# A change to a kernel

A Trainium2 kernel in raw Bass. Each change is traced through the code before it is run; then its result is given, and at the end why.

## The kernel

This version passes the check below. Parts that the changes do not touch are left out, as marked.

~~~python
from contextlib import ExitStack
import concourse.bass as bass
from concourse import mybir
ALU = mybir.AluOpType
ACT = mybir.ActivationFunctionType
AX = mybir.AxisListType
F32 = mybir.dt.float32
BF16 = mybir.dt.bfloat16
I32 = mybir.dt.int32
BIG = 1e30
NEG_SLOPE = 0.2
EPS = 1e-5
class Zone:
    def __init__(self, whole, at=0):
        self.whole, self.at = whole, at
    def take(self, shape, dt=F32):
        cols = 1
# ... lines 18 to 20 left out
        part = self.whole[:, self.at:self.at + words]
# ... lines 22 to 25 left out
        part = part[:, 0:cols]
# ... lines 27 to 34 left out
        self.owner, self.sem = owner, sem
# ... lines 36 to 41 left out
        self.sem, value = sem, 1
# ... lines 43 to 45 left out
def gnn_kernel(nc, a, out):
    N, D = a["x"].shape
    E = a["src"].shape[0]
    LANES = 128
    NT = -(-N // LANES)
    LAST = N - (NT - 1) * LANES
    PAD = NT * LANES
# ... lines 53 to 57 left out
    FC = FF // 128
# ... lines 59 to 66 left out
    ET = -(-E // 128)
    EBLK = -(-ET // 128)
# ... lines 69 to 71 left out
    GS = 16
    HS = GS // 2
    GROUPS = -(-TSTEPS // GS)
    ST = GROUPS * GS
    HALVES = GROUPS * 2
    RING = 5
    SB = -(-ST // 128)
    SPAD = SB * 128
    THALF = ST // 2
# ... lines 81 to 85 left out
    assert GROUPS <= HBATCHES <= 2 * GROUPS
    NODES_AT, LABELS_AT, JOINS_AT = NT + 4, NT + 8, NT + 14
    assert HBATCHES <= 2 * NODES_AT and JOINS_AT + 1 < GROUPS
    PAIR = 2
    WINDOWS = N // PAIR + 1
    ASTEPS = ET + WINDOWS - 1
# ... lines 92 to 97 stand in the diff
    ACOLS = PAIR * ASTEPS
    CH = 512
# ... lines 100 to 106 stand in the diff
        def sem(name):
            return ctx.enter_context(nc.semaphore(name))
        def dram(name, shape, dt=F32):
            return nc.dram_tensor(name, shape, dt).ap()
        ps = [ctx.enter_context(nc.psum_tensor(f"ps{i}", [128, 512], F32)) for i in range(8)]
        turned_in = (ps[0], ps[7])
        product_in = ((ps[1], ps[2], ps[5]), (ps[3], ps[4], ps[6]))
        kv_d = dram("kv_d", [PAD, 2 * D])
        labels_d = dram("labels_d", [SPAD, 128], BF16)
        parts_d = dram("parts_d", [128 * ST, F0])
# ... lines 117 to 123 stand in the diff
        W2_ = D + 2 * H2
        state_d = dram("state_att2", [EDGES + 1, W2_])
        carry_d = dram("carry_att2", [PAD + LANES, W2_])
        X = sb("X", [128, NT, D])
        R = sb("R", [128, NT, D])
# ... lines 129 to 134 left out
        part = Zone(zone)
        ring = part.take([RING, HS * 2 * D])
        labels = [part.take([GS * 128], BF16) for b in range(2)]
# ... lines 138 to 160 left out
        part = Zone(T1_ends)
# ... lines 162 to 165 left out
        part = Zone(zone)
# ... lines 167 to 174 left out
        part = Zone(spread[0])
        step_valid = part.take([THALF])
        part = Zone(hot.rearrange("p s n -> p (s n)"))
# ... lines 178 to 180 left out
        part = Zone(zone)
# ... lines 182 to 187 left out
        part = Zone(zone, RING * HS * 2 * D)
# ... lines 189 to 193 left out
        part = Zone(parts_out[0].rearrange("p s w -> p (s w)"))
        total_sum = part.take([1 + SPAD])
        part = Zone(zone, hist_at)
# ... lines 197 to 200 left out
        part = Zone(zone, hist_at)
# ... lines 202 to 206 left out
        part = Zone(zone)
# ... lines 208 to 211 left out
        step_lo = part.take([ASTEPS], BF16)
        step_col = part.take([ASTEPS], BF16)
        iota_lo_rep = part.take([128, AK], BF16)
        iota_col_rep = part.take([HID, AK], BF16)
        src_hot = [part.take([128, AK], BF16) for b in range(2)]
        col_hot = [part.take([HID, AK], BF16) for b in range(2)]
        pair_plane = part.take([EBLK, 128], BF16)
# ... lines 219 to 225 stand in the diff
        merged = [part.take([CH]) for b in range(2)]
        summed = zone[:, 0:NT * D].rearrange("p (t d) -> p t d", d=D)
        part = Zone(zone)
        finals = part.take([2 * NT * W2_])
        final_state, final_carry = finals[:, 0:NT * W2_], finals[:, NT * W2_:]
        run = [finals[:, b * (J + 1) * W2_:(b + 1) * (J + 1) * W2_] for b in range(2)]
# ... lines 232 to 259 left out
        iota_i = sb("iota_i", [128, 128], I32)
        odd_i = sb("odd_i", [128, 128], I32)
        node_i = sb("node_i", [128, NT], I32)
        part_id_i = sb("part_id_i", [128, 1], I32)
        iota_f = sb("iota_f", [128, 128])
        iota1_f = sb("iota1_f", [128, 128])
        part_id = sb("part_id", [128, 1])
        minus_id1 = sb("minus_id1", [128, 1])
        ident = sb("ident", [128, 128])
        expand = sb("expand", [H0, 128])
        ones = sb("ones", [128, 128])
        zeros = sb("zeros", [128, 624])
        ones_b = sb("ones_b", [128, 1], BF16)
# ... lines 273 to 275 left out
        node_f = sb("node_f", [128, NT])
        tiles_past = sb("tiles_past", [128, NT])
        smaller = sb("smaller", [128, 128], BF16)
        within = sb("within", [128, NT])
        edge_ends = sb("edge_ends", [128, NT + 1])
        edge_starts = sb("edge_starts", [128, NT])
        degree = sb("degree", [128, NT])
# ... lines 283 to 289 stand in the diff
        neutral0 = sb("neutral0", [128, F0 + H0])
        neutral2 = sb("neutral2", [128, W2_])
        lane_cols = sb("lane_cols", [128, 8])
        carry_to_i = sb("carry_to_i", [128, 1], I32)
# ... lines 294 to 298 left out
        outdeg = sb("outdeg", [128, NT])
        row_ok = sb("row_ok", [128, 1])
        xT = [sb(f"xT{b}", [128, 128]) for b in range(2)]
        hT = sb("hT", [128, FC * 128])
        hT2 = sb("hT2", [128, FC * 128])
        hidden = (hT[:, :], hT2[:, :])
        hb = sb("hb", [128, FC, 128])
# ... lines 306 to 312 stand in the diff
        b1 = sb("b1", [128, FC])
        pw = sb("pw", [128, FC])
        rows_in = {n: sb("row_" + n, [128, D]) for n in
# ... lines 316 to 343 left out
        halves = (range(0, -(-NT // 2)), range(-(-NT // 2), NT))
# ... lines 345 to 354 left out
        neutral_written = sem("neutral_written")
        lanes_loaded, types_loaded = sem("lanes_loaded"), sem("types_loaded")
        hr_scattered = [sem(f"hr_scattered{b}") for b in range(2)]
        hr_entered, score_ends_loaded = sem("hr_entered"), sem("score_ends_loaded")
        dve_done = sem("dve_done")
        stored_out = sem("stored_out")
# ... lines 361 to 367 stand in the diff
        TS = {n: Signals(n, sem) for n in ("proj", "ffn", "typed", "gcn")}
        norms = ("ln1", "ln2", "x0", "x1", "x2", "x3")
        turns = {"var": norms, "sd": norms, "ln": ("ln1", "ln2"), "x": ("x0", "x1", "x2", "x3"),
                 "deg": ("deg0", "deg1"), "sqrt": ("deg0", "deg1"), "fd": ("0", "1"), "fe": ("0", "1"),
                 "end": ("steps", "MprevT", "md", "EG", "CTx", "carry"), "flip": ("m", "MM", "EG", "C")}
# ... lines 373 to 382 left out
        def view(ap, spec, **kw):
            return ap.rearrange(spec, **kw)
# ... lines 385 to 397 left out
        def _(sp):
# ... lines 399 to 432 left out
            def labels_of(g):
# ... lines 434 to 436 left out
                sp.dma_start(labels[b], view(labels_d[g * GS:(g + 1) * GS, :], "s e -> (s e)").partition_broadcast(128)).then_inc(FS[f"labels{b}"], 16)
            def label_rows_of(g):
# ... lines 439 to 441 left out
                sp.dma_start(label_rows[b],
                             labels_d[g * GS:(g + 1) * GS, :].unsqueeze(1).to_broadcast([GS, H0, 128])).then_inc(FS[f"rows{b}"], 16)
            for g in range(2):
                labels_of(g)
                label_rows_of(g)
            sp.wait_ge(consts_ready, 1)
# ... lines 448 to 453 stand in the diff
            sp.dma_start(view(hre_d[0:EDGES, :], "(p r c) w -> p r (c w)", p=128, r=pieces),
                         zeros[:, 0:EL * H2 // pieces].unsqueeze(1).to_broadcast([128, pieces, EL * H2 // pieces])).then_inc(neutral_written, 16)
            parts_rows = view(parts_d, "(p s) w -> p s w", p=128)
# ... lines 457 to 465 left out
            sp.dma_start(view(joins0, "p (t w) -> p t w", w=F0 + H0), view(joins_d[0:PAD, :], "(t p) w -> p t w", p=128)).then_inc(JS["loaded"], 16)
# ... lines 467 to 473 left out
            def edge_state_stores():
# ... lines 475 to 481 left out
                sp.dma_start(view(final_carry, "p (t w) -> p t w", w=w), view(carry_d[0:PAD, :], "(t p) w -> p t w", p=128)).then_inc(S["carries_landed"], 16)
            def adjacency_stores():
                pieces = -(-ASTEPS // STAGED)
                for g in range(pieces):
                    steps = min(STAGED, ASTEPS - g * STAGED)
                    sp.wait_ge(AS["evicted"], (g * STAGED + steps) // PER_BANK)
                    ch, at = g * STAGED * PAIR // CH, g * STAGED * PAIR % CH
                    to = adj_last_d if ch == NCH - 1 else adj_d[ch]
                    sp.dma_start(to[:, :, at:at + PAIR * steps], staged[g % 2][:, :, 0:PAIR * steps]).then_inc(AS[f"stored{g % 2}"], 16)
                for b in range(2):
                    sp.wait_ge(AS[f"stored{b}"], 16 * ((pieces + 1 - b) // 2))
            def sum_stores(k):
                S, done_chunks = SS, k * NCH
                def load(n):
                    w = min(CH, ACOLS - n * CH)
                    source = adj_last_d if n == NCH - 1 else adj_d[n]
                    sp.dma_start(adj[n % 2][:, :, 0:w], source).then_inc(S[f"chunk{n % 2}"], 16)
# ... lines 499 to 512 stand in the diff
            for b in range(2):
                sp.wait_ge(hr_scattered[b], 16 * ((NT + 1 - b) // 2))
# ... lines 515 to 519 left out
            sp.dma_start(out[(NT - 1) * 128:N, :], X[0:LAST, NT - 1, :]).then_inc(stored_out, 16)
            sp.wait_ge(stored_out, 32)
        @block.gpsimd
        def _(pool):
            full = EBLK - 1
            for tile in (*here, *prev):
                last = nc.gpsimd.iota(tile[:, full, :], pattern=[[0, 128]], base=N, channel_multiplier=0)
            last.then_inc(PS["filled"], 1)
            nc.gpsimd.iota(iota_i[:, :], pattern=[[1, 128]], base=0, channel_multiplier=0)
            nc.gpsimd.iota(part_id_i[:, :], pattern=[[0, 1]], base=0, channel_multiplier=1).then_inc(iotas_ready, 1)
# ... lines 530 to 542 left out
            pool.wait_ge(PV.sem, PV["planes_read"] + 1)
            for s in range(TSTEPS):
                h, at = divmod(s, HS)
                if at == 0 and h >= RING:
                    pool.wait_ge(FS["summed"], len(UNITS) * (h - RING + 1))
                nc.gpsimd.indirect_dma_start(out=ring_slots[:, h % RING, at, :], out_offset=None, in_=kv_d,
                                             in_offset=bass.IndirectOffsetOnAxis(ap=edge_src_i[:, s:s + 1], axis=0)).then_inc(FS[f"landed{h % RING}"], 16)
            pool.wait_ge(PV.sem, PV["end rows"])
            for b in range(2):
                pool.wait_ge(FS[f"stored{b}"], 16 * HALVES // 2)
            pool.wait_ge(FS["summed"], len(UNITS) * HALVES)
            for c in range(SB):
                nc.gpsimd.indirect_dma_start(out=end_rows[:, c, :], out_offset=None, in_=parts_d,
                                             in_offset=bass.IndirectOffsetOnAxis(ap=end_row_i[:, c:c + 1], axis=0)).then_inc(JS["ends_landed"], 16)
# ... lines 557 to 574 stand in the diff
                with pool.Fori(1, EHALF + 1) as use:
                    for b in range(2):
                        pool.wait_ge(*table_written)
                        pool.wait_ge(S[f"index{b}"], use)
                        pool.wait_ge(S[f"free{b}"], use)
                        for j in range(J):
                            nc.gpsimd.indirect_dma_start(out=gathered[b][:, j * w:(j + 1) * w], out_offset=None, in_=table,
                                                         in_offset=bass.IndirectOffsetOnAxis(ap=index_cols[b][:, j:j + 1], axis=0)).then_inc(S[f"landed{b}"], 16)
# ... lines 583 to 585 left out
                pool.wait_ge(*event("V:end steps"))
                for t in range(NT):
                    nc.gpsimd.indirect_dma_start(out=final_state[:, t * w:(t + 1) * w], out_offset=None, in_=state_d,
                                                 in_offset=bass.IndirectOffsetOnAxis(ap=last_edge_i[:, t:t + 1], axis=0)).then_inc(S[f"final_landed{int(t in halves[1])}"], 16)
                    if t == NT // 3:
# ... lines 591 to 599 stand in the diff
                nc.gpsimd.indirect_dma_start(out=hre_d, out_offset=bass.IndirectOffsetOnAxis(ap=first_edge_i[:, t:t + 1], axis=0),
                                             in_=hx2[t % 2][:, D + H2:], in_offset=None).then_inc(hr_scattered[t % 2], 16)
            for b in range(2):
                pool.wait_ge(TS["typed"][f"written{b}"], 32 * ((NT + 1 - b) // 2))
            nc.gpsimd.indirect_dma_start(out=hr_enter[:, :], out_offset=None, in_=hr_d,
                                         in_offset=bass.IndirectOffsetOnAxis(ap=enter_i[:, 0:1], axis=0)).then_inc(hr_entered, 16)
# ... lines 606 to 608 left out
        def _(act):
            def done(ins, name):
                ins.then_inc(event("A:" + name)[0], 1)
# ... lines 612 to 615 left out
            nc.scalar.dma_start(X[0:LAST, NT - 1, :], a["x"][(NT - 1) * 128:N, :]).then_inc(x_loaded, 16)
# ... lines 617 to 692 left out
            def with_bias(t, b):
# ... lines 694 to 696 left out
                for c in range(FC):
                    last = nc.scalar.activation(hb[:, c, :], product_in[b][0][:, c * 128:(c + 1) * 128], ACT.Identity, bias=b1[:, c:c + 1])
                last.then_inc(S["read"], 1)
# ... lines 700 to 702 left out
            for q, (c0, w) in enumerate(PLANE_COLS):
                b = 4 * (q % 2)
                act.wait_ge(AS["stepped"], q + 1)
                nc.scalar.copy(step_lo[:, c0:c0 + w], ps[b][:, 0:w])
                nc.scalar.copy(step_same[:, c0:c0 + w], ps[b + 3][:, 0:w]).then_inc(AS["act_read"], 1)
            for i in range(ASTEPS // PER_BANK):
                g, at = divmod(i * PER_BANK, STAGED)
                act.wait_ge(AS["counted"], i + 1)
                if at == 0 and g >= 2:
                    act.wait_ge(AS[f"stored{g % 2}"], 16 * (g // 2))
                nc.scalar.copy(view(staged[g % 2][:, :, PAIR * at:PAIR * (at + PER_BANK)], "p h (j d) -> p h j d", d=PAIR),
                               view(ps[i % 4][:, 0:PER_BANK * HID], "p (j h d) -> p h j d", h=NT, d=PAIR)).then_inc(AS["evicted"], 1)
# ... lines 715 to 725 stand in the diff
            def residual(t, b):
                act.wait_ge(TS["typed"]["first"], t + 1)
                nc.scalar.copy(R[:, t, :], product_in[b][2][:, 0:D]).then_inc(TS["typed"]["second"], 1)
            turned_tiles(TS["typed"], residual)
            S, H = LS, H2
            for b in range(2):
                nc.scalar.copy(index_cols[b], src_lanes[:, b * J:(b + 1) * J]).then_inc(S[f"index{b}"], 1)
            def pair(it):
                for b in range(2):
                    act.wait_ge(S[f"landed{b}"], (it + 1) * (16 * J))
                    nc.scalar.copy(index_cols[b], src_lanes[:, bass.ds(it * (2 * J) + (b + 2) * J, J)]).then_inc(S[f"index{b}"], 1)
# ... lines 737 to 739 left out
            act.wait_ge(*event("V:end md"))
            done(nc.scalar.activation(me[:, :], md[:, :], ACT.Exp), "me")
            for half, part in enumerate(halves):
                act.wait_ge(*event(f"V:fd {half}"))
                for k in range(2):
                    at = slice((k * NT + part[0]) * H, (k * NT + part[-1] + 1) * H)
                    last = nc.scalar.activation(fe[:, at], fd[:, at], ACT.Exp)
# ... lines 747 to 758 left out
        def _(pe):
            def done(ins, name):
                ins.then_inc(event("P:" + name)[0], 1)
# ... lines 762 to 772 left out
            pe.wait_ge(PV.sem, PV["ident"])
# ... lines 774 to 790 left out
            pe.wait_ge(PV.sem, PV["labels"])
# ... lines 792 to 841 left out
            for g in range(GROUPS):
# ... lines 843 to 862 left out
                for i in range(2):
                    h = 2 * g + i
                    pe.wait_ge(FS["weighted"], h + 1)
                    for k, (s0, n) in enumerate(UNITS):
# ... lines 867 to 869 left out
                        for j in range(n):
                            s = s0 + j
                            mm = nc.tensor.matmul(ps[4 + u % 2][:, j * F0:(j + 1) * F0], hot[:, i * HS + s, :], ring_slots[:, h % RING, s, D - H0:2 * D], start=True, stop=True)
                        mm.then_inc(FS["summed"], 1)
                if g == NODES_AT:
# ... lines 875 to 881 stand in the diff
                        pe.wait_ge(PV.sem, PV["starts read"])
                        wait(pe, PV.sem, PV["end labels read"] + q - 1)
                        for k, chosen in enumerate((first_of, last_of)):
                            mm = nc.tensor.matmul(ps[(6, 3)[k]][:, 0:THALF], chosen, label[:, q * THALF:(q + 1) * THALF], start=True, stop=True)
                        mm.then_inc(PT.sem, 1)
                if g == JOINS_AT:
                    pe.wait_ge(PV.sem, PV["join lines"])
                    for c in range(SB):
                        w = min(128, ST - c * 128)
                        for k, lines in enumerate((single, first_label)):
                            mm = nc.tensor.transpose(ps[(6, 3)[k]][0:w, c * 32:(c + 1) * 32], lines[0:32, c * 128:c * 128 + w], ident[0:32, 0:32])
                    mm.then_inc(PT.sem, 1)
            pe.wait_ge(FS["below"], GROUPS)
            pe.wait_ge(PV.sem, PV["join to"])
            for f in range(2):
                for q in range(2):
                    bank = (0, 1, 2, 3)[2 * f + q]
                    half_groups = GROUPS // 2
                    for s in range(GS):
                        mm = nc.tensor.matmul(view(ps[bank][0:H0, 0:THALF], "p (g s) -> p g s", s=GS)[:, :, s], ident[:, s * H0:(s + 1) * H0],
# ... lines 902 to 916 left out
            pe.wait_ge(JA.sem, JA["copied"] + 1)
# ... lines 918 to 935 left out
            def ffn_second(t, b):
                pe.wait_ge(S["hidden"], t + 1)
                wait(pe, S["result"], t - 1)
                for c in range(FC):
                    mm = nc.tensor.matmul(product_in[b][1][:, 0:D], hidden[b][:, c * 128:(c + 1) * 128], W2[:, c, :], start=(c == 0), stop=(c == FC - 1))
# ... lines 941 to 944 left out
            pe.wait_ge(AS["past"], 1)
            for q, (c0, w) in enumerate(PLANE_COLS):
                b = 4 * (q % 2)
                if q >= 2:
                    pe.wait_ge(AS["act_read"], q - 1)
                    pe.wait_ge(AS["dve_read"], q - 1)
                for bank, terms in ((b, ((planes[0], 2),)), (b + 1, ((planes[1], 2),)), (b + 2, ((pair_plane, 2), (planes[3], 2))),
                                    (b + 3, ((signs[:, 0:1, :], 2), (signs[:, 1:2, :], 1)))):
                    for m, (plane, shift) in enumerate(terms):
                        for c in range(EBLK):
                            mm = nc.tensor.matmul(ps[bank][:, 0:w], plane[:, min(c, plane.shape[1] - 1), :], past[:, c, c0 + shift:c0 + shift + w],
                                                  start=(m == 0 and c == 0), stop=(m == len(terms) - 1 and c == EBLK - 1))
                mm.then_inc(AS["stepped"], 1)
            pe.wait_ge(AS["act_read"], len(PLANE_COLS))
# ... lines 959 to 964 stand in the diff
                        pe.wait_ge(AS["evicted"], i - 3)
                    mm = nc.tensor.matmul(ps[i % 4][:, at * HID:(at + 1) * HID], src_hot[n % 2][:, :, j], col_hot[n % 2][:, :, j], start=True, stop=True)
                    if at == PER_BANK - 1:
                        mm.then_inc(AS["counted"], 1)
            def sum_products(k):
                S, done_chunks = SS, k * NCH
                done_halves = k * (NCH - NCH // 2), k * (NCH // 2)
                pe.wait_ge(SS["parts"], k + 1)
                for n in range(NCH + 1):
                    if n < NCH:
                        w = min(CH, ACOLS - n * CH)
                        pe.wait_ge(S[f"chunk{n % 2}"], 16 * (done_halves[n % 2] + n // 2 + 1))
                        if n >= 2:
                            pe.wait_ge(S["scanned"], done_chunks + n - 1)
                        for hi in range(NT):
                            for part in range(3):
                                mm = nc.tensor.matmul(ps[n % 2][:, 0:w], Y_parts[part][:, hi, :], adj[n % 2][:, hi, 0:w],
                                                      start=(hi == 0 and part == 0), stop=(hi == NT - 1 and part == 2))
# ... lines 983 to 994 stand in the diff
            pe.wait_ge(*event("V:x x1"))
            def typed(t, b):
                first_types, last_types, residual = product_in[b]
                wait(pe, S["result"], t - 1)
                wait(pe, S["second"], t - 1)
                nc.tensor.matmul(first_types[:, 0:3 * HXW], xT[b][:, :], Wcat[:, 0:3 * HXW], start=True, stop=True)
                nc.tensor.matmul(last_types[:, 0:2 * HXW], xT[b][:, :], Wcat[:, 3 * HXW:5 * HXW], start=True, stop=True)
                nc.tensor.matmul(residual[:, 0:D], xT[b][:, :], Wcat[:, 5 * HXW:], start=True, stop=True).then_inc(S["first"], 1)
            turned_tiles(TS["typed"], X, typed)
            H, F = H2, D + H2
            pe.wait_ge(*event("V:end steps"))
            done(nc.tensor.transpose(ps[0][0:H, 0:128], lane_end[:, F:F + H], ident[:, :]), "flip m")
            pe.wait_ge(*event("V:end MprevT"))
            nc.tensor.transpose(ps[0][:, 0:H], MT[0:H, :], ident[0:H, 0:H])
            done(nc.tensor.transpose(ps[0][:, H:2 * H], MprevT[0:H, :], ident[0:H, 0:H]), "flip MM")
            pe.wait_ge(*event("V:end EG"))
# ... lines 1011 to 1033 left out
        def _(dve):
            v = nc.vector
            n_done = [0]
            def done(ins, name=None):
                if name:
                    ins.then_inc(event("V:" + name)[0], 1)
                    dve.wait_ge(*event("V:" + name))
                else:
                    n_done[0] += 1
                    ins.then_inc(dve_done, 1)
                    dve.wait_ge(dve_done, n_done[0])
            def told(ins, signal, value):
                ins.then_inc(signal, 1)
                dve.wait_ge(signal, value)
# ... lines 1048 to 1100 left out
            def col(k):
                return lane_cols[:, k:k + 1]
# ... lines 1103 to 1122 left out
            for c, rows in al_pieces:
                done(v.tensor_reduce(al_sums[0:rows, :, c], al_rows[0:rows, :, c, :], AX.X, ALU.add))
                for g in range(2):
                    last = v.tensor_scalar(hb[0:rows, 2 * c + g, :], ones[0:rows, :], al_sums[0:rows, g, c:c + 1], None, ALU.mult)
            last.then_inc(PV.sem, 1)
            for q, (bank_label, bank_tile, bank_count) in enumerate(((4, 5, 6), (3, 0, 7))):
                cols = slice(q * THALF, (q + 1) * THALF)
# ... lines 1130 to 1132 left out
                told(v.scalar_tensor_tensor(label[:, cols], ps[bank_label][:, 0:THALF], 1.0, step_valid, ALU.add, ALU.mult), PV.sem, PV["planes_read"] + q)
            v.memset(label[:, ST:], 0.0).then_inc(PV.sem, 1)
            dve.wait_ge(PT.sem, PT["al rows"])
            v.tensor_copy(linT[:, :], ps[6][:, 0:128])
            done(v.tensor_copy(view(alr[:, :, :, :], "p g t i -> p (g t i)"), ps[5][:, 0:2 * NTYPE * 32]))
            dve.wait_ge(PT.sem, PT["contT"])
            v.tensor_copy(penaltyT[:, :], ps[0][0:H2, 0:128]).then_inc(PV.sem, 1)
# ... lines 1140 to 1149 stand in the diff
            v.tensor_scalar(odd_i[:, :], iota_i[:, :], H0 - 1, None, ALU.bitwise_and)
            done(v.tensor_copy(slot_f[:, :], join_to_i))
            done(v.tensor_copy(expand[:, :], odd_i[0:H0, :]))
            done(v.tensor_scalar(expand[:, :], expand[:, :], part_id[0:H0, 0:1], None, ALU.is_equal))
            v.memset(edge_ends[:, 0:1], 0.0).then_inc(consts_ready, 1)
            dve.wait_ge(PT.sem, PT["planes"] + 1)
            v.tensor_copy(node_col0, iota_f[:, :])
            done(v.tensor_copy(node_row, iota1_f[:, :]))
            def hist(n):
# ... lines 1159 to 1162 left out
                v.tensor_tensor(hi_hot[b], bc(node_col0[:, 0:NT].unsqueeze(2), [128, NT, HK]), bc(src_hi[:, at].unsqueeze(1), [128, NT, HK]), ALU.is_equal).then_inc(FS["hist"], 1)
            def past_of(t):
                if t >= 2:
                    dve.wait_ge(FS["past_used"], t - 1)
                for c in range(EBLK):
                    last = v.tensor_scalar(past_node[t % 2][:, c, :], iota_f[:, :], float(128 * t), first_dst[:, c:c + 1], ALU.add, ALU.is_ge)
                last.then_inc(FS["past"], 1)
# ... lines 1170 to 1174 left out
            def nodes():
                dve.wait_ge(FS["counted"], NT)
                v.scalar_tensor_tensor(edge_ends[:, 1:], tiles_past[:, :], 128.0, within[:, :], ALU.mult, ALU.add)
                done(v.tensor_scalar(last_f[:, :], tiles_past[:, :], 1.0, float(ET), ALU.max, ALU.min))
                told(v.tensor_scalar(edge_ends[:, 1:], edge_ends[:, 1:], -128.0, float(E), ALU.add, ALU.min), PV.sem, PV["ends"])
                v.tensor_scalar(degree[:, :], node_f[:, :], part_id[:, 0:1], 1.0 / 128, ALU.subtract, ALU.mult)
                done(v.tensor_scalar(col(2), part_id[:, :], float(ST), -1.0, ALU.mult, ALU.add))
                done(v.tensor_tensor(last_f[:, :], last_f[:, :], degree[:, :], ALU.add))
                done(v.tensor_scalar(last_part_i[:, :], last_f[:, :], col(2), None, ALU.add))
# ... lines 1184 to 1194 stand in the diff
                done(v.tensor_scalar(last_f[:, :], edge_ends[:, 1:], -1.0 - EDGES, None, ALU.add))
                done(v.tensor_tensor(last_f[:, :], last_f[:, :], filled[:, :], ALU.mult))
                done(v.tensor_scalar(last_edge_i[:, :], last_f[:, :], float(EDGES), None, ALU.add))
                done(v.tensor_scalar(last_f[:, :], node_f[:, :], float(EDGES), None, ALU.add))
                done(v.tensor_tensor(last_f[:, :], last_f[:, :], empty[:, :], ALU.mult))
                done(v.tensor_tensor(filled[:, :], filled[:, :], edge_starts[:, :], ALU.mult))
                done(v.tensor_tensor(first_edge_i[:, :], last_f[:, :], filled[:, :], ALU.add))
            def end_labels(q):
                cols = slice(q * THALF, (q + 1) * THALF)
                dve.wait_ge(PT.sem, PT["end labels"] + q)
                v.tensor_copy(first_label[:, cols], ps[6][:, 0:THALF])
                told(v.tensor_copy(last_label[:, cols], ps[3][:, 0:THALF]), PV.sem, PV["end labels read"] + q)
# ... lines 1207 to 1241 left out
                        told(v.tensor_tensor(keys, keys, view(ps[n % 2][:, :], "p (s d) -> p s d", d=D), ALU.mult), FS["product"], n + 1)
# ... lines 1243 to 1310 left out
            dve.wait_ge(JT.sem, JT["ends"])
# ... lines 1312 to 1337 left out
            dve.wait_ge(JA.sem, JA["copied"] + 1)
# ... lines 1339 to 1436 left out
            dve.wait_ge(AS["iota"], 1)
# ... lines 1438 to 1441 left out
            v.tensor_scalar(pair_plane, planes[2], 2.0, None, ALU.add).then_inc(AS["past"], 1)
            for q, (c0, w) in enumerate(PLANE_COLS):
                b = 4 * (q % 2)
                dve.wait_ge(AS["stepped"], q + 1)
                done(v.tensor_tensor(off[:, 0:w], ps[b + 2][:, 0:w], step2_i[:, c0:c0 + w], ALU.subtract))
                done(v.tensor_scalar(off_by[:, 0:w], off[:, 0:w], 0.0, 1.0, ALU.max, ALU.min))
                done(v.tensor_tensor(off_by[:, 0:w], off[:, 0:w], off_by[:, 0:w], ALU.is_equal))
                done(v.tensor_scalar(off[:, 0:w], off[:, 0:w], 1.0, None, ALU.add))
                done(v.scalar_tensor_tensor(off[:, 0:w], ps[b + 1][:, 0:w], 1.0 / 64, off[:, 0:w], ALU.mult, ALU.add))
# ... lines 1451 to 1459 stand in the diff
                v.tensor_tensor(src_hot[b], iota_lo_rep, bc(step_lo[:, at].unsqueeze(1), [128, 128, AK]), ALU.is_equal)
                v.tensor_tensor(col_hot[b], iota_col_rep, bc(step_col[:, at].unsqueeze(1), [128, HID, AK]), ALU.is_equal).then_inc(AS["onehots"], 1)
            def gcn_sum(k):
                S, done_chunks = SS, k * NCH
                told(v.tensor_tensor(T1[:, :, :], X[:, :, :], over_nodes(dis[k]), ALU.mult), S["table"], k + 1)
                if k == 0:
                    dve.wait_ge(AS["counted"], ASTEPS // PER_BANK)
                    for b in range(2):
                        dve.wait_ge(AS[f"stored{b}"], 16 * ((-(-ASTEPS // STAGED) + 1 - b) // 2))
# ... lines 1469 to 1473 left out
                for n in range(NCH):
                    w, b = min(CH, ACOLS - n * CH), n % 2
                    dve.wait_ge(S["product"], done_chunks + n + 1)
                    if n >= 2:
                        dve.wait_ge(S["turned"], done_chunks + n - 1)
                    for d in range(PAIR):
                        first = 0.0 if n == 0 else merged[1 - b][:, CH - PAIR + d:CH - PAIR + d + 1]
                        last = v.tensor_tensor_scan(view(merged[b][:, 0:w], "p (s d) -> p s d", d=PAIR)[:, :, d],
                                                    step_same[:, n * CH // PAIR:(n * CH + w) // PAIR],
                                                    view(ps[b][:, 0:w], "p (s d) -> p s d", d=PAIR)[:, :, d], first, ALU.mult, ALU.add)
                    told(last, S["scanned"], done_chunks + n + 1)
                for half, part in enumerate(halves):
                    ts = slice(part[0], part[-1] + 1)
                    dve.wait_ge(S[f"final_landed{half}"], 16 * len(part) * (k + 1))
                    done(v.tensor_tensor(T1[:, ts, :], T1[:, ts, :], summed[:, ts, :], ALU.add))
                    for t in part:
                        if k == 0:
                            last = v.scalar_tensor_tensor(X[:, t, :], T1[:, t, :], dis[k][:, t:t + 1], X[:, t, :], ALU.mult, ALU.add)
                        else:
                            last = v.tensor_scalar(R[:, t, :], T1[:, t, :], dis[k][:, t:t + 1], None, ALU.mult)
                    done(last, "agg3" if k and half else None)
# ... lines 1495 to 1527 left out
            def pair(it):
# ... lines 1529 to 1533 left out
                for b in range(2):
# ... lines 1535 to 1559 left out
                    for j in range(J):
# ... lines 1561 to 1563 left out
                        ins = v.tensor_tensor(states[:, j + 1, 0:F], scaled, items[:, j, :], ALU.add)
# ... lines 1565 to 1648 left out
    return run(nc, [arrays], core_ids=[0]).results[0]["out_x"]
~~~

## The check

Each version is built for the chip and then run in the instruction-level simulator with its race detector on. The run must end, and the outputs must be finite and agree with the reference within bounds. A version can fail by a data race, a semaphore race, a deadlock, NaN or inf, wrong values, a read of memory that it has not written, or a refusal by the build. The simulator fills memory that was never written with NaN and refuses most reads of bytes that still belong to an earlier tile.

## Change 1, to the kernel above

~~~diff
--- before.py
+++ after.py
@@ -92,6 +92,7 @@
     assert PAIR == 2 and ASTEPS % 16 == 0
     AK = 16
     ABATCHES = ASTEPS // AK
+    PLACES_AT = 8
     HID = PAIR * NT
     PER_BANK = 8
     STAGED = 128
@@ -100,7 +101,11 @@
     NCH = -(-ACOLS // CH)
     LASTCH = ACOLS - (NCH - 1) * CH
     PLANE_COLS = [(c, min(512, ASTEPS - c)) for c in range(0, ASTEPS, 512)]
-    assert LASTCH % 128 == 0
+    assert CH == 4 * 128 and LASTCH == 128
+    SBLK = -(-ASTEPS // 128)
+    SUM_BLOCKS = [[(n * CH // PAIR + q * 128, min(128, ASTEPS - n * CH // PAIR - q * 128), d) for q in range(max(1, min(CH, ACOLS - n * CH) // 256)) for d in range(PAIR)]
+                  for n in range(NCH)]
+    CHUNK_BLOCKS = [sum(len(blocks) for blocks in SUM_BLOCKS[n % 2:n + 1:2]) for n in range(NCH)]
     with ExitStack() as ctx:
         def sb(name, shape, dt=F32):
             return ctx.enter_context(nc.sbuf_tensor(name, shape, dt))
@@ -117,7 +122,7 @@
         joins_d = dram("joins_d", [PAD + SPAD, F0 + H0])
         adj_d = dram("adj_d", [NCH - 1, 128, NT, CH], BF16)
         adj_last_d = dram("adj_last_d", [128, NT, LASTCH], BF16)
-        sums_d = [dram(f"sums{k}_d", [ACOLS, D]) for k in range(2)]
+        sums_d = [dram(f"sums{k}_d", [PAD + 128, D]) for k in range(2)]
         h_d = dram("h_d", [PAD, D + H2])
         hr_d = dram("hr_d", [PAD, H2])
         hre_d = dram("hre_d", [EDGES + PAD, H2])
@@ -219,7 +224,12 @@
         part = Zone(zone)
         staged = [part.take([NT, PAIR * STAGED], BF16) for b in range(2)]
         assert part.at <= EBLK * (ASTEPS + 2) // 2
-        step_same = sb("step_same", [128, ASTEPS], BF16)
+        step_same = sb("step_same", [128, SBLK * 128 + 2], BF16)
+        sum_to_i = sb("sum_to_i", [128, PAIR, SBLK], I32)
+        step_at_i = sb("step_at_i", [128, SBLK], I32)
+        step_at = sb("step_at", [128, SBLK])
+        same_at = sb("same_at", [128, 2 * SBLK])
+        tiles_in = sb("tiles_in", [128, 1 + SBLK])
         part = Zone(zone)
         adj = [part.take([NT, CH], BF16) for b in range(2)]
         Y_parts = [part.take([NT, D], BF16) for k in range(3)]
@@ -283,7 +293,6 @@
         empty = sb("empty", [128, NT])
         filled = sb("filled", [128, NT])
         last_f = sb("last_f", [128, NT])
-        last_sum_i = sb("last_sum_i", [128, NT], I32)
         last_part_i = sb("last_part_i", [128, NT], I32)
         last_edge_i = sb("last_edge_i", [128, NT], I32)
         first_edge_i = sb("first_edge_i", [128, NT], I32)
@@ -306,7 +315,8 @@
         hn = sb("hn", [128, FC, 128])
         rows_out = (hb, hn)
         last_of, Wprod, preceding, corner = (hn[:, c, :] for c in range(4))
-        first_of, pair_of = hb[:, 2, :], hb[:, 3, :]
+        up_to = xT[0]
+        first_of = hb[:, 2, :]
         Wqkv = sb("Wqkv", [128, 3 * D])
         W1 = sb("W1", [128, FF])
         W2 = sb("W2", [128, FC, D])
@@ -361,7 +371,7 @@
         PS, FS, JS, LS, AS, SS = (Signals(n, sem) for n in ("prep", "first", "join", "att2", "adj", "sums"))
         PT = Marks(sem("prep_turned"), ("planes", 2), ("turned", 2), ("al rows", 1), ("contT", 1), ("starts", 1), ("end labels", 2), ("join rows", 1))
         PV = Marks(sem("prep_made"), ("ident", 1), ("steps past", 1), ("cont", 1), ("al sums", 1), ("planes_read", 2), ("labels", 1), ("cont read", 1),
-                   ("end rows", 1), ("ends", 1), ("starts read", 1), ("sum_last", 1), ("end labels read", 2), ("join lines", 1), ("join to", 1))
+                   ("end rows", 1), ("ends", 1), ("starts read", 1), ("end labels read", 2), ("join lines", 1), ("join to", 1))
         JT = Marks(sem("join_turned"), ("ends", 1), ("spread", 2), ("end rows", 1), ("turned", 1))
         JV = Marks(sem("join_made"), ("ends read", 1), ("diffs", 1), ("totals", 1), ("rows", 1))
         JA = Marks(sem("join_copied"), ("exps", 1), ("copied", 2))
@@ -448,6 +458,8 @@
             sp.dma_start(view(joins_d, "(k p) w -> p k w", p=128),
                          neutral0[:, :].unsqueeze(1).to_broadcast([128, NT + SB, F0 + H0])).then_inc(neutral_written, 16)
             sp.dma_start(state_d[EDGES:, :], zeros[0:1, 0:W2_]).then_inc(neutral_written, 16)
+            for k in range(2):
+                sp.dma_start(sums_d[k][N:PAD, :], zeros[0:PAD - N, 0:D]).then_inc(neutral_written, 16)
             sp.dma_start(view(carry_d, "(k p) w -> p k w", p=128),
                          neutral2[:, :].unsqueeze(1).to_broadcast([128, NT + 1, W2_])).then_inc(neutral_written, 16)
             pieces = next(r for r in range(1, EL) if EL % r == 0 and EL * H2 // r <= zeros.shape[1])
@@ -499,14 +511,14 @@
                 sp.wait_ge(SS["table"], k + 1)
                 load(0)
                 load(1)
-                for n in range(NCH):
-                    if n + 2 < NCH:
-                        sp.wait_ge(S["product"], done_chunks + n + 1)
-                        load(n + 2)
-                    w = min(CH, ACOLS - n * CH)
-                    sp.wait_ge(S["copied"], done_chunks + n + 1)
-                    sp.dma_start(view(sums_d[k][n * CH:n * CH + w, :], "(q p) d -> p q d", p=128),
-                                 rows_out[n % 2][:, 0:w // 128, :]).then_inc(S[f"rows_stored{n % 2}"], 16)
+                for n in range(NCH - 2):
+                    sp.wait_ge(S["product"], done_chunks + n + 1)
+                    load(n + 2)
+                for b in range(2):
+                    sp.wait_ge(S[f"rows_stored{b}"], 16 * (k + 1) * CHUNK_BLOCKS[NCH - 2 + b])
+                for half, part in enumerate(halves):
+                    sp.dma_start(summed[:, part[0]:part[-1] + 1, :],
+                                 view(sums_d[k][part[0] * 128:(part[-1] + 1) * 128, :], "(t p) d -> p t d", p=128)).then_inc(S[f"final_landed{half}"], 16)
             adjacency_stores()
             sum_stores(0)
             tile_tables(TS["typed"], [((h_d, hx2[b][:, 0:D + H2]), (hr_d, hx2[b][:, D + H2:])) for b in range(2)])
@@ -557,18 +569,18 @@
             for t in range(NT):
                 nc.gpsimd.indirect_dma_start(out=finals0[:, t * F0:(t + 1) * F0], out_offset=None, in_=parts_d,
                                              in_offset=bass.IndirectOffsetOnAxis(ap=last_part_i[:, t:t + 1], axis=0)).then_inc(JS[f"final_landed{int(t in halves[1])}"], 16)
-            pool.wait_ge(neutral_written, 16 * 4)
+            pool.wait_ge(neutral_written, 16 * 6)
             pool.wait_ge(JV.sem, JV["rows"])
             for c in range(SB):
                 nc.gpsimd.indirect_dma_start(out=joins_d, out_offset=bass.IndirectOffsetOnAxis(ap=join_to_i[:, c:c + 1], axis=0),
                                              in_=join_rows[:, c, :], in_offset=None).then_inc(JS["scattered"], 16)
             def sums_of(k):
                 S = SS
-                for b in range(2):
-                    pool.wait_ge(S[f"rows_stored{b}"], 16 * ((NCH + 1 - b) // 2) * (k + 1))
-                for t in range(NT):
-                    nc.gpsimd.indirect_dma_start(out=summed[:, t, :], out_offset=None, in_=sums_d[k],
-                                                 in_offset=bass.IndirectOffsetOnAxis(ap=last_sum_i[:, t:t + 1], axis=0)).then_inc(S[f"final_landed{int(t in halves[1])}"], 16)
+                for n in range(NCH):
+                    pool.wait_ge(S["copied"], k * NCH + n + 1)
+                    for q, (s0, w, d) in enumerate(SUM_BLOCKS[n]):
+                        nc.gpsimd.indirect_dma_start(out=sums_d[k], out_offset=bass.IndirectOffsetOnAxis(ap=sum_to_i[0:w, d, s0 // 128:s0 // 128 + 1], axis=0),
+                                                     in_=rows_out[n % 2][0:w, q, :], in_offset=None).then_inc(S[f"rows_stored{n % 2}"], 16)
             def edge_steps(table, table_written):
                 S = LS
                 w = table.shape[1]
@@ -591,9 +603,10 @@
                         pool.wait_ge(*event("V:end carry"))
                         nc.gpsimd.indirect_dma_start(out=carry_d, out_offset=bass.IndirectOffsetOnAxis(ap=carry_to_i[:, 0:1], axis=0),
                                                      in_=carry_row[:, 0:w], in_offset=None).then_inc(S["carry_scattered"], 16)
-            pool.wait_ge(PV.sem, PV["sum_last"])
             pool.wait_ge(*event("V:ln ln1"))
             nc.gpsimd.iota(step2_i, pattern=[[2, ASTEPS]], base=2, channel_multiplier=0).then_inc(AS["iota"], 1)
+            nc.gpsimd.iota(step_at_i[:, :], pattern=[[128, SBLK]], base=0, channel_multiplier=1).then_inc(AS["places"], 1)
+            pool.wait_ge(AS["sum_to"], 1)
             sums_of(0)
             for t in range(NT):
                 pool.wait_ge(TS["typed"]["result"], t + 1)
@@ -715,11 +728,11 @@
             def sum_rows(k):
                 S, done_chunks = SS, k * NCH
                 for n in range(NCH):
-                    w = min(CH, ACOLS - n * CH)
                     act.wait_ge(S["turned"], done_chunks + n + 1)
                     if n >= 2:
-                        act.wait_ge(S[f"rows_stored{n % 2}"], 16 * (k * ((NCH + 1 - n % 2) // 2) + n // 2))
-                    nc.scalar.copy(view(rows_out[n % 2][:, 0:w // 128, :], "p q d -> p (q d)"), ps[2 + n % 2][:, 0:w]).then_inc(S["copied"], 1)
+                        act.wait_ge(S[f"rows_stored{n % 2}"], 16 * (k * CHUNK_BLOCKS[NCH - 2 + n % 2] + CHUNK_BLOCKS[n - 2]))
+                    rows, cols = SUM_BLOCKS[n][0][1], len(SUM_BLOCKS[n]) * D
+                    nc.scalar.copy(view(rows_out[n % 2][0:rows, :, :], "p q d -> p (q d)")[:, 0:cols], ps[2 + n % 2][0:rows, 0:cols]).then_inc(S["copied"], 1)
             sum_rows(0)
             sqrt_var("x1")
             act.wait_ge(*event("V:x x1"))
@@ -875,7 +888,6 @@
                     pe.wait_ge(PV.sem, PV["ends"])
                     nc.tensor.matmul(ps[6][:, 0:NT], preceding, edge_ends[:, 1:NT + 1], start=True, stop=False)
                     nc.tensor.matmul(ps[6][:, 0:NT], corner, edge_ends[:, 0:NT], start=False, stop=True)
-                    nc.tensor.matmul(ps[6][:, 32:32 + NT], pair_of, tiles_past[:, :], start=True, stop=True)
                     nc.tensor.matmul(ps[3][:, 0:NT], zero_b[:, :], zero_b[:, 0:NT], start=False, stop=True).then_inc(PT.sem, 1)
                 for q in range(2):
                     if g == LABELS_AT + 2 * q:
@@ -959,6 +971,15 @@
             pe.wait_ge(AS["dve_read"], len(PLANE_COLS))
             for n in range(ABATCHES):
                 pe.wait_ge(AS["onehots"], n + 1)
+                if n == PLACES_AT:
+                    for k in range(2):
+                        for c in range(SBLK):
+                            mm = nc.tensor.matmul(ps[4][:, k * SBLK + c:k * SBLK + c + 1], step_same[0:1, c * 128 + k:(c + 1) * 128 + k], ones_b[0:1, :], start=True, stop=True)
+                    mm.then_inc(AS["turned_same"], 1)
+                if n == PLACES_AT + 4:
+                    pe.wait_ge(AS["same_at"], 1)
+                    nc.tensor.matmul(ps[5][:, 0:SBLK], up_to[:, :], same_at[:, 0:SBLK], start=True, stop=True)
+                    nc.tensor.matmul(ps[5][:, SBLK:2 * SBLK], ones[:, :], same_at[:, 0:SBLK], start=True, stop=True).then_inc(AS["counted_same"], 1)
                 for j in range(AK):
                     i, at = divmod(n * AK + j, PER_BANK)
                     if at == 0 and i >= 4:
@@ -983,12 +1004,12 @@
                         mm.then_inc(S["product"], 1)
                     if n >= 1:
                         m = n - 1
-                        w = min(CH, ACOLS - m * CH)
                         pe.wait_ge(S["scanned"], done_chunks + m + 1)
                         if m >= 2:
                             pe.wait_ge(S["copied"], done_chunks + m - 1)
-                        for q in range(w // 128):
-                            mm = nc.tensor.transpose(ps[2 + m % 2][:, q * 128:(q + 1) * 128], merged[m % 2][:, q * 128:(q + 1) * 128], ident[:, :])
+                        for q, (s0, w, d) in enumerate(SUM_BLOCKS[m]):
+                            at = s0 - m * CH // PAIR
+                            mm = nc.tensor.transpose(ps[2 + m % 2][0:w, q * D:(q + 1) * D], merged[m % 2][:, PAIR * at + d:PAIR * (at + w):PAIR], ident[:, :])
                         mm.then_inc(S["turned"], 1)
             sum_products(0)
             S = TS["typed"]
@@ -1140,10 +1161,7 @@
             v.tensor_scalar(preceding, iota_f[:, :], 1.0, part_id[:, 0:1], ALU.subtract, ALU.is_equal)
             v.tensor_scalar(corner, iota_f[:, :], 0.0, None, ALU.is_equal)
             v.tensor_scalar(col(5), part_id[:, :], 127.0, None, ALU.is_equal)
-            v.tensor_scalar(col(6), part_id[:, :], 0.0, None, ALU.is_equal)
-            done(v.tensor_scalar(odd_i[:, :], iota_i[:, :], 1, None, ALU.bitwise_or))
-            done(v.tensor_copy(pair_of, odd_i[:, :]))
-            v.tensor_scalar(pair_of, pair_of, part_id[:, 0:1], None, ALU.is_equal)
+            done(v.tensor_scalar(col(6), part_id[:, :], 0.0, None, ALU.is_equal))
             v.tensor_scalar(corner, corner, col(5), None, ALU.mult)
             v.tensor_scalar(last_of, ones[:, :], col(5), None, ALU.mult)
             v.tensor_scalar(first_of, ones[:, :], col(6), None, ALU.mult)
@@ -1184,11 +1202,7 @@
             def node_starts():
                 dve.wait_ge(PT.sem, PT["starts"])
                 v.tensor_copy(edge_starts[:, :], ps[6][:, 0:NT])
-                v.tensor_copy(outdeg[:, :], ps[3][:, 0:NT])
-                told(v.tensor_scalar(last_f[:, :], ps[6][:, 32:32 + NT], 1.0, float(ET), ALU.max, ALU.min), PV.sem, PV["starts read"])
-                done(v.tensor_scalar(last_f[:, :], last_f[:, :], float(PAIR), -float(PAIR), ALU.mult, ALU.add))
-                done(v.tensor_tensor(last_f[:, :], last_f[:, :], node_f[:, :], ALU.add))
-                v.tensor_scalar(last_sum_i[:, :], last_f[:, :], float(ACOLS - 1), None, ALU.min).then_inc(PV.sem, 1)
+                told(v.tensor_copy(outdeg[:, :], ps[3][:, 0:NT]), PV.sem, PV["starts read"])
                 done(v.tensor_tensor(degree[:, :], edge_ends[:, 1:], edge_starts[:, :], ALU.subtract))
                 done(v.tensor_scalar(empty[:, :], degree[:, :], 0.0, None, ALU.is_equal))
                 done(v.tensor_scalar(filled[:, :], empty[:, :], -1.0, 1.0, ALU.mult, ALU.add))
@@ -1451,9 +1465,33 @@
                 told(v.tensor_tensor(step_col[:, c0:c0 + w], off[:, 0:w], off_by[:, 0:w], ALU.mult), AS["dve_read"], q + 1)
             dve.wait_ge(AS["act_read"], len(PLANE_COLS))
             v.memset(step_same[:, 0:1], 0.0)
+            v.memset(step_same[:, ASTEPS:], 0.0)
             v.tensor_copy(iota_lo_rep, bc(iota_f[:, :].unsqueeze(2), [128, 128, AK]))
             done(v.tensor_scalar(iota_col_rep, bc(iota_f[:, 0:HID].unsqueeze(2), [128, HID, AK]), 1.0, None, ALU.add))
+            def sum_places():
+                dve.wait_ge(AS["turned_same"], 1)
+                v.tensor_scalar(up_to[:, :], iota_f[:, :], part_id[:, 0:1], None, ALU.is_ge)
+                v.tensor_copy(same_at[:, :], ps[4][:, 0:2 * SBLK]).then_inc(AS["same_at"], 1)
+            def sum_targets():
+                dve.wait_ge(AS["counted_same"], 1)
+                dve.wait_ge(AS["places"], 1)
+                v.tensor_copy(step_at[:, :], step_at_i[:, :])
+                v.memset(tiles_in[:, 0:1], 0.0)
+                done(v.tensor_copy(tiles_in[:, 1:], ps[5][:, SBLK:2 * SBLK]))
+                done(v.tensor_tensor_scan(tiles_in[:, 1:], ones[:, 0:SBLK], tiles_in[:, 1:], 0.0, ALU.mult, ALU.add))
+                done(v.tensor_tensor(step_at[:, :], step_at[:, :], tiles_in[:, 0:SBLK], ALU.subtract))
+                done(v.tensor_tensor(step_at[:, :], step_at[:, :], ps[5][:, 0:SBLK], ALU.subtract))
+                v.tensor_scalar(same_at[:, SBLK:], same_at[:, SBLK:], -1.0, 1.0, ALU.mult, ALU.add)
+                done(v.tensor_scalar(step_at[:, :], step_at[:, :], float(PAIR), col(3), ALU.mult, ALU.subtract))
+                for d, by in enumerate((tiles_in[:, 1:], same_at[:, 0:SBLK])):
+                    done(v.scalar_tensor_tensor(by, step_at[:, :], float(d), same_at[:, SBLK:], ALU.add, ALU.mult))
+                    last = v.tensor_scalar(sum_to_i[:, d, :], by, col(3), None, ALU.add)
+                last.then_inc(AS["sum_to"], 1)
             for n in range(ABATCHES):
+                if n == PLACES_AT + 2:
+                    sum_places()
+                if n == PLACES_AT + 8:
+                    sum_targets()
                 b, at = n % 2, slice(n * AK, (n + 1) * AK)
                 if n >= 2:
                     dve.wait_ge(AS["counted"], (n - 1) * AK // PER_BANK)
~~~

### Trace

1. Hunks in order.
 - Constants: `PLACES_AT`, the assert `LASTCH == 128`, `SBLK`, `SUM_BLOCKS`, `CHUNK_BLOCKS`.
 - `sums_d` becomes `[PAD + 128, D]`.
 - `step_same` grows; `sum_to_i`, `step_at_i`, `step_at`, `same_at`, `tiles_in` are new.
 - `last_sum_i` goes; `pair_of` goes; `up_to = xT[0]`; mark "sum_last" goes.
 - SP: two zero stores on `neutral_written`; `sum_stores` no longer stores rows, and loads `summed` with one DMA per half on `final_landed{half}`.
 - Pool: neutral wait 6; `sums_of` scatters `rows_out` into `sums_d` on `rows_stored`; a new iota `step_at_i`; a wait on `sum_to`.
 - ACT `sum_rows`: new counts and shapes.
 - PE: `pair_of` matmul removed; new matmuls into ps[4] and ps[5]; strided transposes of `merged`.
 - DVE: `pair_of` and `last_sum_i` work removed; `sum_places` and `sum_targets` added.

2. Neutral stores. Printed increments are joins, state, two sums, carry and hre: six, so `16 * 6` agrees. The source `zeros[0:PAD - N, 0:D]` is issued after `sp.wait_ge(consts_ready, 1)`. Any other waiter on this semaphore lies in left-out lines.

3. Marks. "sum_last" loses its mark, its increment (`last_sum_i ... then_inc(PV.sem, 1)`) and its Pool wait together. `told(v.tensor_copy(outdeg...), PV.sem, PV["starts read"])` keeps one increment for "starts read", so the later marks shift by one consistently. `done` on `col(6)` now also follows `col(5)` in the Vector queue, so `corner * col(5)` is ordered. Closed.

4. Target columns. `step_same` has SBLK·128 + 2 columns; for k = 1 the last block ends at SBLK·128 + 1. `v.memset(step_same[:, ASTEPS:], 0.0)` fills the tail, and ACT fills the middle before `act_read`, which PE awaits in full. Operands are bf16 [1,128] and [1,1] into an fp32 [128,1] PSUM column, which is legal. Each matmul has start=True, but no column accumulates, so clearing the bank's bits costs nothing. ps[4] and ps[5] were drained by `act_read` and `dve_read`; the adjacency loop uses ps[0] to ps[3].

5. Can the new handshake cycle? PE at n = 8 needs onehots 9, which DVE issues before its n = 10. `sum_places` then waits for `turned_same`, which PE gives at n = 8. DVE batch 12 needs counted 22, PE batches 0 to 10. PE at n = 12 needs onehots 13 and `same_at`; both come. `sum_targets` at DVE n = 16 needs `counted_same`, from PE n = 12. No cycle, provided ABATCHES exceeds 16; the sizes are left out.

6. Values. `up_to[k, m]` is m >= k, so ps[5][:, 0:SBLK] is an inclusive prefix within a block, and `tiles_in[:, 0:SBLK]` holds the exclusive total of earlier blocks. Step minus count gives the window. `(2*window - col(3) + d) * (1 - same_next) + col(3)` sends the last step of a window to row 2·window + d, and every other step to `col(3)`. What `col(3)` holds is written in left-out lines; a row PAD + lane would fit the extra 128 rows. In-place steps have a `done` between writer and reader. `same_at[:, 0:SBLK]` is overwritten only after `counted_same`.

7. Blocks. A full chunk has 4 blocks of w = 128; the last has 2 blocks with w = 64, rows = 64, cols = 2·D. `merged[:, PAIR*at+d : PAIR*(at+w) : PAIR]` has w columns: 0 to 254 for at = 0, d = 0, and 257 to 511 for at = 128, d = 1. The fp32 transpose lands in `ps[0:w, q*D:(q+1)*D]`. Shapes agree with ACT's copy and Pool's `rows_out[0:w, q, :]`.

8. Does the parity of `CHUNK_BLOCKS[NCH - 2 + b]` match semaphore b? Only if NCH is even. For NCH = 4 the totals are 8 and 6, as incremented. For NCH = 5 the waits would be 8 on `rows_stored0` and 10 on `rows_stored1`, against 10 and 8 incremented, which hangs on the second. NCH is left out, so this stays open.

9. Are the scatters ordered among themselves? Blocks d = 0 and d = 1 of one chunk send the same lanes to the same spare row, with no wait between them. The Trainium skill's DMA page says two DMAs on one queue are not ordered in completion. If `col(3)` is the same row per lane for every block, these are unordered writes to DRAM bytes that nobody reads. Whether the detector counts actual rows of an indirect write on one queue cannot be settled here. A possible race, not certain.

10. The load of `summed`. It overlaps `adj[0]` in `zone`. SP waits for both `rows_stored` totals; each scatter follows `copied`, `turned`, `scanned` and `product`, so PE has finished with `adj`. Reuse is safe. The DRAM read follows all scatters through the same waits.

11. Now the consumer. Old producer: for each t in NT, one DMA with +16 on `final_landed{int(t in halves[1])}`, so 16·len(part) per half per k. New producer:
 `for half, part in enumerate(halves): sp.dma_start(summed[:, part[0]:part[-1] + 1, :], ...).then_inc(S[f"final_landed{half}"], 16)`
 That is one DMA, +16 per half per k. The skill's DMA page has a DMA's full completion worth 16, whatever its shape.
 The waiter in `gcn_sum`, which the diff does not touch, is
 `dve.wait_ge(S[f"final_landed{half}"], 16 * len(part) * (k + 1))`.
 For k = 0 and half 0 it asks 16·ceil(NT/2). With NT = 8 for illustration that is 64 against 16.

12. Can any other increment fill the gap? `S` is SS in both; the Pool loop that raised this semaphore for SS is replaced, and JS and LS have their own signals. The second +16 comes in `sum_stores(1)`, whose first wait is `SS["table"], 2`, told by DVE at the start of `gcn_sum(1)`, behind the blocked wait. So the value stays at 16. The wait would be met only if each half held one tile (NT <= 2). NT is not printed, but splitting into halves and the test `t == NT // 3` point to many tiles; with NT = 3 the first half already asks 32.

13. Forecast. The unmatched `final_landed` count is met on every schedule with more than one tile in a half: DVE stops in `gcn_sum(0)`, X is never updated and the later stages wait behind it. The NCH parity would also be a hang, earlier, if NCH were odd. The shared spare row could be reported first as a race, but that rests on unseen lines and on detector detail. A hang is expected.

Verdict before the run: it deadlocks (chance of passing: 3 in 100).

### Result

The version failed with a data race.

~~~text
RaceCondition: Single-core race (core 0)
WRITE(sums0_d) without proper synchronization with prior op WRITE(sums0_d) that updates sums_rows_stored0 to 16, but this WRITE only waited on sums_rows_stored0 >= 0. Both are SDMA packets (numbered per (queue, engine) ring, over the whole run, in the order their producers registered them): prior is packet #869 on SWDGE queue 0 (qPoolDynamic) engine 0; current is packet #870 on SWDGE queue 0 (qPoolDynamic) engine 0: same ring (engine 0), but no packet from #869 up to (not including) #870 carries DMB or WB, and a bit on the later packet itself orders nothing before it. Remedy: DMB or WB on the  [cut]
Prior Instruction I-3509 :  PL DMACopy out=[dt.float32@sums0_d_set:[[128, 3328], [1, 128]]] in=[dt.float32@hb_set:[[512, 128], [1, 128]], dt.int32@sum_to_i_set:[[38, 128], [1, 1]], R[Pool_last_index_3507]] queue=qPoolDynamic mode=Copy oob_is_err=True cce_op=AluOpType.bypass single_packet=False ant_dge_precooked=False  update:S[sums_rows_stored0]+=16
Current Instruction I-3512 :  PL DMACopy out=[dt.float32@sums0_d_set:[[128, 3328], [1, 128]]] in=[dt.float32@hb_set+128:[[512, 128], [1, 128]], dt.int32@sum_to_i_set+19:[[38, 128], [1, 1]], R[Pool_last_index_3510]] queue=qPoolDynamic mode=Copy oob_is_err=True cce_op=AluOpType.bypass single_packet=False ant_dge_precooked=False  update:S[sums_rows_stored0]+=16
~~~

## Trying a fix

Step 9 found it: I-3509 and I-3512, packets #869 and #870, scatter d = 0 and d = 1 blocks into shared spare rows of `sums0_d`. Each step and d needs its own row, as `joins_d` likely has. Step 11's `final_landed` count must also become one DMA per half.

~~~diff
--- before.py
+++ after.py
@@ -123,5 +123,5 @@
         adj_d = dram("adj_d", [NCH - 1, 128, NT, CH], BF16)
         adj_last_d = dram("adj_last_d", [128, NT, LASTCH], BF16)
-        sums_d = [dram(f"sums{k}_d", [PAD + 128, D]) for k in range(2)]
+        sums_d = [dram(f"sums{k}_d", [PAD + ACOLS, D]) for k in range(2)]
         h_d = dram("h_d", [PAD, D + H2])
         hr_d = dram("hr_d", [PAD, H2])
@@ -1480,11 +1480,12 @@
                 done(v.tensor_copy(tiles_in[:, 1:], ps[5][:, SBLK:2 * SBLK]))
                 done(v.tensor_tensor_scan(tiles_in[:, 1:], ones[:, 0:SBLK], tiles_in[:, 1:], 0.0, ALU.mult, ALU.add))
-                done(v.tensor_tensor(step_at[:, :], step_at[:, :], tiles_in[:, 0:SBLK], ALU.subtract))
-                done(v.tensor_tensor(step_at[:, :], step_at[:, :], ps[5][:, 0:SBLK], ALU.subtract))
+                done(v.tensor_tensor(same_at[:, 0:SBLK], tiles_in[:, 0:SBLK], ps[5][:, 0:SBLK], ALU.add))
                 v.tensor_scalar(same_at[:, SBLK:], same_at[:, SBLK:], -1.0, 1.0, ALU.mult, ALU.add)
-                done(v.tensor_scalar(step_at[:, :], step_at[:, :], float(PAIR), col(3), ALU.mult, ALU.subtract))
-                for d, by in enumerate((tiles_in[:, 1:], same_at[:, 0:SBLK])):
-                    done(v.scalar_tensor_tensor(by, step_at[:, :], float(d), same_at[:, SBLK:], ALU.add, ALU.mult))
-                    last = v.tensor_scalar(sum_to_i[:, d, :], by, col(3), None, ALU.add)
+                v.tensor_scalar(step_at[:, :], step_at[:, :], float(PAIR), float(PAD), ALU.mult, ALU.add)
+                done(v.tensor_scalar(same_at[:, 0:SBLK], same_at[:, 0:SBLK], -float(PAIR), -float(PAD), ALU.mult, ALU.add))
+                done(v.tensor_tensor(same_at[:, 0:SBLK], same_at[:, 0:SBLK], same_at[:, SBLK:], ALU.mult))
+                done(v.tensor_tensor(step_at[:, :], step_at[:, :], same_at[:, 0:SBLK], ALU.add))
+                for d in range(PAIR):
+                    last = v.tensor_scalar(sum_to_i[:, d, :], step_at[:, :], float(d), None, ALU.add)
                 last.then_inc(AS["sum_to"], 1)
             for n in range(ABATCHES):
@@ -1523,5 +1524,5 @@
                 for half, part in enumerate(halves):
                     ts = slice(part[0], part[-1] + 1)
-                    dve.wait_ge(S[f"final_landed{half}"], 16 * len(part) * (k + 1))
+                    dve.wait_ge(S[f"final_landed{half}"], 16 * (k + 1))
                     done(v.tensor_tensor(T1[:, ts, :], T1[:, ts, :], summed[:, ts, :], ALU.add))
                     for t in part:
~~~

Kept steps go to row 2·window + d, others to PAD + 2·step + d, so no two scattered rows coincide and all lie below PAD + ACOLS. The `final_landed` wait now equals its one DMA per half and round. The printed 3328 and 38 give NT = 25, SBLK = 19 and, with LASTCH = 128, NCH = 10, so the parity holds. The main risk is a later fault hidden behind this race, in left-out lines or in the second round. Chance of passing: 82 in 100.

The patched version passed the check.

The run confirms that the two edits together suffice in the simulator; the patched version was not run on a chip. The `final_landed` edit was not tested alone. The patch cures the race with distinct rows and adds no order between scatters. It gives up only DRAM space: `ACOLS` spare rows per table in place of 128. That `joins_d` has a row of its own per step is a guess at left-out lines, as the cause's "likely" admits. That `col(3)` names a spare row also rests on left-out lines; that both values of d add the same `col(3)` is printed.

## Why change 1 failed

The change sends both d rows of every step that is not the last of its window to row `col(3)`, in separate scatters. Without a wait, a barrier or an explicit drain between them, sharing one ring does not order a write after an earlier write. The Trainium skill's DMA page agrees: descriptors start in order but may finish writing out of order. Before the change each chunk was stored to its own range of `sums_d` rows, and the indirect DMAs only read them.

The second fault's rule: each DMA adds its `then_inc` amount, here 16, whatever its shape, so one load per half is worth 16, not 16 per tile.

On a chip the double write does no harm if the shared rows are the spare ones: `sum_stores` reads only rows below PAD, so either order leaves dead bytes.

The trace in hindsight. Step 9 found the pair, then closed with "A possible race, not certain", because the detector might ignore a shared row on one queue. `col(3)` added for both d and the missing wait already pointed to an unordered double write on every schedule, whatever `col(3)` holds.

Step 13 then ranked the hang first. Yet the scatters of `sums_of(0)` precede the loads that raise `final_landed`, so the race is met earlier.

Steps 11 and 12 are sound: with PAD = 3200, half 0 has 13 tiles and DVE asks 208 against 16. By the count, that second fault would hang a chip too (not run); the patched version waits for `16 * (k + 1)` and lacks it.

Step 8's open question closes with the sizes in the message: a last chunk of 64 steps gives ASTEPS = 2368 and an even NCH of 10; the totals 20 and 18 match the increments.

To carry over. When several DMAs write one table, check whether two of them with no wait or barrier between them can name the same row. A dummy row for unwanted lanes counts as well: if `col(3)` is a spare row, this checker reported the write pair although nobody reads it.
